# A change to a kernel

A Trainium2 kernel in raw Bass. Each change is traced through the code before it is run; then its result is given, and at the end why.

## The inputs

From the reference program:

~~~python
kernel_name = 'mk_seq_preln_d1_jaxref_r8_666f2c'
~~~

The reference program's inputs, by name, type and shape:

~~~text
L0_attn_x: float32 [4, 1024, 128]
L0_attn_q_w: float32 [128, 128]
L0_attn_k_w: float32 [128, 128]
L0_attn_v_w: float32 [128, 128]
L0_attn_o_w: float32 [128, 128]
L0_ffn_Wqkv: float32 [6, 128, 3072]
L0_ffn_q_scale: float32 [6, 64]
L0_ffn_k_scale: float32 [6, 64]
L0_ffn_Wo: float32 [6, 1024, 128]
L0_ffn_ln_g: float32 [6, 128]
L0_ffn_ln_b: float32 [6, 128]
L0_ffn_W1: float32 [6, 128, 682]
L0_ffn_b1: float32 [6, 682]
L0_ffn_W2: float32 [6, 341, 128]
L0_ffn_b2: float32 [6, 128]
~~~

## The kernel

This version passes the check below. Parts that the changes do not touch are left out, as marked.

~~~python
import numpy as np
import concourse.bass as bass
from concourse import mybir
from contextlib import ExitStack
F32 = mybir.dt.float32
F32R = mybir.dt.float32r
BF16 = mybir.dt.bfloat16
ALU = mybir.AluOpType
# ... lines 9 to 15 stand in the diff
    def __init__(self, x, wqkv, q_scale, w1, wo):
        self.B, self.L, self.D = x.shape
        self.depth = wqkv.shape[0]
        self.inner = wqkv.shape[2] // 3
# ... lines 20 to 28 left out
START = 1
# ... lines 30 to 32 left out
def inverse_root(dve, y, x, xh, t, source, floor, op, step, base):
    dve.tensor_scalar(x, source, floor, None, op).then_inc(step, 1)
    dve.wait_ge(step, START + base + 1)
    dve.tensor_scalar(y.bitcast(I32), x.bitcast(I32), -0.5, float(0x5f3759df), ALU.mult, ALU.add).then_inc(step, 1)
    dve.tensor_scalar(xh, x, -0.5, None, ALU.mult).then_inc(step, 1)
    dve.wait_ge(step, START + base + 3)
    for k in range(3):
        dve.tensor_tensor(t, y, y, ALU.mult).then_inc(step, 1)
        dve.wait_ge(step, START + base + 4 + 3 * k)
        dve.tensor_tensor(t, t, xh, ALU.mult).then_inc(step, 1)
        dve.wait_ge(step, START + base + 5 + 3 * k)
        dve.scalar_tensor_tensor(y, t, 1.5, y, ALU.add, ALU.mult).then_inc(step, 1)
        dve.wait_ge(step, START + base + 6 + 3 * k)
class TokenNorm:
    GROUP = 4
    def __init__(self, nc, ctx, name, x_all, ident, turned_ps):
        def sb(part, shape):
            return ctx.enter_context(nc.sbuf_tensor(f"{name}_{part}", shape, F32))
        self.sems = []
        def sem(part):
            self.sems.append(ctx.enter_context(nc.semaphore(f"{name}_{part}")))
            return self.sems[-1]
        n = self.GROUP
        self.x_all, self.ident, self.ps = x_all, ident, turned_ps
# ... lines 57 to 60 left out
        self.normed, self.turned = sem("normed"), sem("turned")
        self.gate = sem("gate")
    def vector(self, dve, t):
# ... lines 64 to 72 left out
        inverse_root(dve, r[:, 0, :], r[:, 1, :], r[:, 2, :], r[:, 3, :], self.mv[:, :, 1], 1e-5, ALU.add,
                     self.root_step, ROOT * t)
        dve.wait_ge(self.turned, START + t)
        for k in range(n):
            dve.tensor_scalar(self.xn[:, k, :], self.x_all[:, t * n + k, :], self.mv[:, k, 0:1],
                              r[:, 0, k:k + 1], ALU.subtract, ALU.mult).then_inc(self.normed, 1)
    def tensor(self, pe, t):
        n = self.GROUP
        pe.wait_ge(self.normed, START + n * (t + 1))
        for k in range(n):
            mm = pe.transpose(self.ps[:, k * P:(k + 1) * P], self.xn[:, k, :], self.ident[:, :])
        mm.then_inc(self.turned, 1)
def prepare(nc, g, x_all, va, ident, x, q_w, k_w, v_w, parts_d):
    B, L, D = g.B, g.L, g.D
    HA, HDA = g.a_heads, g.a_hd
    GT = 4 * P
    GROUPS = B * L // GT
    PER = L // GT
    ctx = ExitStack()
    with ctx:
        def sb(name, shape, dt=F32):
            return ctx.enter_context(nc.sbuf_tensor(name, shape, dt))
        def ps(name, shape):
            return ctx.enter_context(nc.psum_tensor(name, shape, F32))
        sems = []
        def sem(name):
            sems.append(ctx.enter_context(nc.semaphore(name)))
            return sems[-1]
# ... lines 101 to 139 left out
        def _(pe):
            pe.wait_ge(w_in, START + 48)
            with pe.Fori(0, GROUPS) as t:
# ... lines 143 to 148 left out
                for k in range(4):
                    mm = pe.matmul(p_v[:, k * P:(k + 1) * P], xnT[:, k * P:(k + 1) * P], w[:, 2, :], start=True, stop=True)
                mm.then_inc(v_done, 1)
        @block.scalar
        def _(act):
            act.wait_ge(va_pad, START + 1)
            with act.Fori(0, GROUPS) as t:
# ... lines 156 to 159 left out
                for i in range(2):
                    act.wait_ge(qk_done, START + 2 * t + i + 1)
                    act.activation(qkf[:, i, :], p_qk[:, i, :], ACT.Copy,
                                   scale=1.0 / float(np.sqrt(HDA)) if i == 0 else 1.0).then_inc(qkf_ok, 1)
# ... lines 164 to 183 left out
def hand_over(nc, g, x_all, hT, ident, x1_d):
    GT = 4 * P
    PER = g.L // GT
# ... lines 187 to 215 left out
def causal_attention(nc, g, x_all, va, ident, identb, cmask, o_w, parts_d, bias_d):
    B, L, D = g.B, g.L, g.D
    HA, HDA = g.a_heads, g.a_hd
    NB = L // P
    QUADS = HA // 4
    ROWS = 9 * HDA
    MROW = 96
# ... lines 223 to 226 left out
    with ctx:
        def sb(name, shape, dt=F32):
            return ctx.enter_context(nc.sbuf_tensor(name, shape, dt))
        def ps(name, shape):
            return ctx.enter_context(nc.psum_tensor(name, shape, F32))
        sems = []
        def sem(name):
            sems.append(ctx.enter_context(nc.semaphore(name)))
            return sems[-1]
# ... lines 236 to 254 left out
        maxed = sem("max_scores")
# ... lines 256 to 280 left out
        def _(sp):
            sp.dma_start(wo[:, :], o_w).then_inc(wo_in, 16)
            sp.wait_ge(stacks_clear, START + 1)
            def fill(b, q):
# ... lines 285 to 290 left out
                for a in range(3):
                    for c in range(3):
                        r = (a * 3 + c) * HDA
                        for i, (st, part) in enumerate(((qst, a), (kst, c))):
                            src = parts_d[b, i, part, 32 * q:32 * q + 32, :].rearrange("(h d) n -> d h n", d=HDA)
# ... lines 296 to 299 left out
            def max_rows(b, q):
                G = b * QUADS + q
                sp.wait_ge(m_step, START + 4 * (G + 1))
                for h in range(4):
                    for part in range(3):
                        dst = qst[MROW + part:MROW + part + 1, q % 2, h, :].rearrange("p (i n) -> p i n", n=P)
# ... lines 306 to 315 left out
        def _(pe):
            def max_piece(b, q, n):
# ... lines 318 to 329 left out
                mm = pe.matmul(out, qst[0:MROW, s, h, P * I:P * (I + 1)], kst[0:MROW, s, h, c0:c1],
                               start=True, stop=not diag)
                if diag:
                    mm = pe.matmul(out[:, c1 - c0 - P:c1 - c0], identb[:, :], cmask[:, :], start=False, stop=True)
# ... lines 334 to 339 left out
            def scores_t(b, q, k, h):
# ... lines 341 to 349 left out
                for J, at in PACKS[k]:
                    lo = J * P
                    while lo < L:
# ... lines 353 to 355 left out
                        mm = pe.matmul(p_exp[:, h % 2, o:o + hi - lo], kst[:, s, h, J * P:(J + 1) * P],
                                       qst[:, s, h, lo:hi], start=True, stop=not diag)
                        if diag:
                            mm = pe.matmul(p_exp[:, h % 2, o:o + P], cmask[:, :], identb[:, :],
                                           start=False, stop=True)
                        lo = hi
                mm.then_inc(st_done, 1)
            def pv(b, q, k):
# ... lines 364 to 370 left out
                for J, at in PACKS[k]:
                    for seg in range(2):
                        lo, hi = max(J * P, 512 * seg), 512 * (seg + 1)
                        if lo >= hi:
                            continue
                        for h in range(4):
                            o = at + lo - J * P
                            mm = pe.matmul(p_pv[32 * h:32 * h + HDA + 1, lo:hi], vc[:, J, 4 * q + h, :],
# ... lines 379 to 381 left out
            def turn_o(b, q):
                G = b * QUADS + q
                pe.wait_ge(ot_ok, START + G + 1)
                for i in range(NB):
                    mm = pe.transpose(p_pv[:, i * P:(i + 1) * P], ot[:, i * P:(i + 1) * P], ident[:, :])
                mm.then_inc(ot_turn, 1)
            def out_proj(b):
                pe.wait_ge(on_ok, START + QUADS * (b + 1))
                for i in range(NB):
                    mm = pe.transpose(p_pv[:, i * P:(i + 1) * P], on[:, i, :], ident[:, :])
                mm.then_inc(on_turn, 1)
                pe.wait_ge(onT_ok, START + b + 1)
                for i in range(NB):
                    mm = pe.matmul(p_pv[:, i * P:(i + 1) * P], onT[:, i * P:(i + 1) * P], wo[:, :], start=True, stop=True)
# ... lines 396 to 440 left out
        def _(dve):
            NPI = 4 * len(PIECES)
            def maxima(b, q):
# ... lines 444 to 456 left out
                dve.tensor_scalar(mrow[:, :], p_max[0:32, 0, 0:P], -1.0, None, ALU.mult).then_inc(m_read, 1)
# ... lines 458 to 465 left out
            def normalise(b, q):
                G = b * QUADS + q
                dve.wait_ge(ot_turn, START + G + 1)
                o = p_pv[:, :].rearrange("p (i h r) -> p i h r", h=4, r=32)
                dve.reciprocal(osum[:, :, :], o[:, :, :, HDA]).then_inc(o_rec, 1)
                dve.wait_ge(o_rec, START + G + 1)
                dve.wait_ge(on_turn, START + b)
                dve.tensor_tensor(on[:, :, 32 * q:32 * q + 32].rearrange("p i (h d) -> p i h d", d=HDA),
                                  o[:, :, :, 0:HDA], osum[:, :, :].unsqueeze(3).broadcast_to([P, NB, 4, HDA]),
                                  ALU.mult).then_inc(on_ok, 1)
# ... lines 476 to 479 left out
            with dve.Fori(0, B) as b:
# ... lines 481 to 484 left out
                for q in range(QUADS):
                    if q + 1 < QUADS:
# ... lines 487 to 490 left out
                dve.tensor_tensor(xb, xb, p_pv[:, :].rearrange("p (i n) -> p i n", n=P), ALU.add).then_inc(x1_ok, 1)
def deep_layers(nc, g, hT, ident, tabs, maskt, wqkv, qsc, ksc, wo, ln_g, ln_b, w1, b1, w2, b2):
    B, L, D = g.B, g.L, g.D
    NB, H, HD, CH, W, KEYS = g.blocks, g.heads, g.hd, g.chunks, g.window, g.keys
    HALF = HD // 2
    IN = g.inner
    FC = g.fchunks
# ... lines 498 to 500 left out
    PAIRS = H // 2
    QUADS = H // 4
    ctx = ExitStack()
    with ctx:
        def sb(name, shape, dt=F32):
            return ctx.enter_context(nc.sbuf_tensor(name, shape, dt))
        def ps(name, shape):
            return ctx.enter_context(nc.psum_tensor(name, shape, F32))
        sems = []
        def sem(name):
            sems.append(ctx.enter_context(nc.semaphore(name)))
            return sems[-1]
        wqkv_in = sb("wqkv_in", [P, 3 * IN])
        wqkv_hi = sb("wqkv_hi", [P, 3 * IN], F32R)
        wqkv_lo = sb("wqkv_lo", [P, 3 * IN], F32R)
        wo_in = sb("wo_in", [P, CH, D])
        wo_s = sb("wo_s", [P, CH, D])
# ... lines 518 to 524 left out
        scl_in = sb("scl_in", [P, 2, HD])
        rot = sb("rot", [P, 2, 2, NB, HD])
        xs_hi = sb("xs_hi", [P, L], F32R)
# ... lines 528 to 542 stand in the diff
        pr = sb("pr", [P, H, KEYS])
        nmax = sb("nmax", [P, H])
        psumr = sb("psumr", [P, H])
        rsum = sb("rsum", [P, H])
        pT = sb("pT", [P, H, P])
        pTp = sb("pTp", [P, H, W])
        oT = sb("oT", [P, CH, P])
# ... lines 550 to 560 left out
        pq = ps("pq", [P, 2, 2, 512])
        psc = ps("psc", [P, 2, 512])
        ptr = ps("ptr", [P, 2, 512])
# ... lines 564 to 570 left out
        xs_sem = sem("xs_split")
        proj = sem("projected")
        squared = sem("squared")
# ... lines 574 to 582 stand in the diff
        kcopy = sem("k_prev_copied")
        scored = sem("scored")
        maxed = sem("maxed")
# ... lines 586 to 591 left out
        o_ok = sem("o_ready")
        wod = sem("wo_done")
        resid = sem("attn_residual")
# ... lines 595 to 617 left out
        def _(sp):
            sp.wait_ge(pads, START + 1)
            with sp.Fori(0, g.depth) as l:
# ... lines 621 to 623 left out
                for s in range(2):
# ... lines 625 to 629 left out
                    for c in range(FC):
                        m = min(P, F - c * P)
                        sp.dma_start(vec_in[0:m, s * FC + c:s * FC + c + 1],
                                     b1v[l, s, c * P:c * P + m].unsqueeze(1)).then_inc(w_in, 16)
# ... lines 634 to 636 left out
                for i, t in enumerate((ln_g, ln_b, b2)):
                    sp.dma_start(vec_in[:, 2 * FC + i:2 * FC + i + 1], t[l].unsqueeze(1)).then_inc(w_in, 16)
                for i, t in enumerate((qsc, ksc)):
                    sp.dma_start(scl_in[:, i, :], t[l].partition_broadcast(P)).then_inc(w_in, 16)
        @block.tensor
# ... lines 642 to 667 stand in the diff
                        pe.wait_ge(evac, START + 8 * G + t - 1)
                    else:
# ... lines 670 to 684 stand in the diff
                for h in range(2):
                    if j == 0:
                        rhs = kT[:, p, W:W + P]
                        out = psc[:, p % 2, h * 256 + W:h * 256 + KEYS]
                    else:
                        rhs = kT[:, p, k0:k0 + KEYS]
                        out = psc[:, p % 2, h * 256:h * 256 + KEYS]
                    mm = pe.matmul(out, qTz[:, p, h, :], rhs, start=True, stop=True)
                mm.then_inc(scored, 1)
            def turn_p(n, j, q):
                G = n * NB + j
                pe.wait_ge(scaled, START + QUADS * G + q + 1)
                pe.wait_ge(evac, START + 8 * G + 4 + q - 1)
                for i in range(4):
                    mm = pe.transpose(ptr[:, q % 2, i * P:(i + 1) * P], pr[:, 4 * q + i, W:KEYS], ident[:, :])
                mm.then_inc(turned, 1)
            def values(n, j, q):
                G = n * NB + j
# ... lines 703 to 717 stand in the diff
                                       start=False, stop=True)
                if q % 2:
                    mm.then_inc(pvd, 1)
            def out_proj(n, j):
                G = n * NB + j
# ... lines 723 to 735 stand in the diff
                pe.matmul(pq[:, 0, 0, :], ones[:, :], fs[:, t * GT:(t + 1) * GT], start=True, stop=True).then_inc(f_mean, 1)
                pe.wait_ge(f_sq, START + M + 1)
                for k in range(GT // P):
                    mm = pe.matmul(pq[:, 0, 1, k:k + 1], csq[:, k * P:(k + 1) * P], ones[:, 0:1], start=True, stop=True)
                mm.then_inc(f_var, 1)
                pe.wait_ge(f_rstd, START + M + 1)
                pe.matmul(pq[:, 0, 1, :], one[:, :], rstd[:, :], start=True, stop=True).then_inc(f_spread, 1)
                pe.wait_ge(f_lo, START + M + 1)
                for c in range(FC):
                    for s in (1, 0):
                        out = pq[:, (c + 1) % 2, 1 - s, :]
# ... lines 747 to 753 left out
                pe.wait_ge(resid, START + (n + 1) * NB)
                pe.wait_ge(f_res, START + M)
                for c in range(FC):
                    pe.wait_ge(f_u, START + FC * M + c + 1)
                    mm = pe.matmul(psc[:, 1, :], w2_s[:, c, :], u[:, c, :], start=(c == 0), stop=(c == FC - 1))
                mm.then_inc(f_out, 1)
            pe.wait_ge(pads, START + 1)
            with pe.Fori(0, g.depth) as l:
                pe.wait_ge(w_dve, START + 5 * (l + 1))
                pe.wait_ge(w_pool, START + POOL_STEPS * (l + 1))
                pe.sem_inc(pe_gate, 1)
# ... lines 765 to 791 stand in the diff
        def _(act):
# ... lines 793 to 810 stand in the diff
                    if part == 0:
                        act.activation(qTz[0:64, 4 * half:4 * half + 4, 0, :], src[0:64], ACT.Copy)
                        op = act.activation(qTz[64:P, 4 * half:4 * half + 4, 1, :], src[64:P], ACT.Copy)
                    else:
                        o = W + (j % 2) * P
                        op = act.activation(kT[:, 4 * half:4 * half + 4, o:o + P], src, ACT.Copy)
                    op.then_inc(evac, 1)
                    if t == 1 and j % 2 == 0 and j > 0:
                        act.wait_ge(evac, START + 8 * G)
# ... lines 820 to 832 stand in the diff
                act.wait_ge(turned, START + 8 * G + 5 + q)
                act.activation(pT[:, 4 * q:4 * q + 4, :].rearrange("p h n -> p (h n)"), ptr[:, q % 2, :],
                               ACT.Copy).then_inc(evac, 1)
# ... lines 836 to 842 stand in the diff
                act.wait_ge(f_cen, START + M + 1)
                act.activation(csq[:, :], cen[:, :], ACT.Square).then_inc(f_sq, 1)
                act.wait_ge(f_xn, START + M + 1)
                act.activation(xg[:, :], xn[:, :], ACT.Identity, bias=vec[:, 2 * FC + 1:2 * FC + 2],
                               scale=vec[:, 2 * FC:2 * FC + 1]).then_inc(f_xg, 1)
                for c in range(FC):
                    act.wait_ge(f_gate, START + FC * M + c + 1)
                    act.activation(gl[:, c, :], pq[:, (c + 1) % 2, 0, :], ACT.Gelu,
                                   bias=vec[:, FC + c:FC + c + 1]).then_inc(f_gelu, 1)
            act.wait_ge(pads, START + 1)
            with act.Fori(0, g.depth) as l:
# ... lines 854 to 880 stand in the diff
        def _(dve):
            def sums(n, j, part):
                G = n * NB + j
                dve.wait_ge(squared, START + 2 * G + part + 1)
                dve.tensor_reduce(ss[:, part, :], sq[:, part, :].rearrange("p (h d) -> p h d", d=HD), X, ALU.add)\
                    .then_inc(summed, 1)
# ... lines 887 to 912 stand in the diff
                k0 = W if j == 0 else 0
                dve.sem_inc(dve_gate, 1)
                for h in range(2):
                    op = dve.tensor_tensor_reduce(pr[:, 2 * p + h, k0:KEYS], psc[:, p % 2, h * 256 + k0:h * 256 + KEYS],
# ... lines 917 to 922 stand in the diff
                if q == 0:
                    dve.wait_ge(scaled, START + QUADS * G)
                dve.reciprocal(rsum[:, 4 * q:4 * q + 4], psumr[:, 4 * q:4 * q + 4]).then_inc(recip, 1)
            def prev_turn(n, j, q):
                G = n * NB + j
                dve.wait_ge(scaled, START + QUADS * G + q + 1)
                if q == 0:
                    dve.wait_ge(pvd, START + 2 * G)
                dve.transpose(pTp[P - W:P, 4 * q:4 * q + 4, :], pr[0:W, 4 * q:4 * q + 4, 0:W]).then_inc(pprev, 1)
            def residual(n, b, j):
# ... lines 933 to 939 stand in the diff
                for s in range(2):
                    lo, off = 64 * s, 1 - s
                    dve.tensor_copy(xs_hi[lo:lo + 64, :], hT[lo:lo + 64, b, off:off + L]).then_inc(xs_sem, 1)
                dve.wait_ge(xs_sem, START + 4 * n + 2)
                for s in range(2):
                    lo, off = 64 * s, 1 - s
                    dve.tensor_tensor(xs_lo[lo:lo + 64, :], hT[lo:lo + 64, b, off:off + L],
                                      xs_hi[lo:lo + 64, :].bitcast(F32), ALU.subtract).then_inc(xs_sem, 1)
            def mlp(n, b, t):
# ... lines 949 to 951 left out
                dve.tensor_tensor(cen[:, :], fs[:, tok], pq[:, 0, 0, :], ALU.subtract).then_inc(f_cen, 1)
                dve.wait_ge(f_var, START + M + 1)
                inverse_root(dve, mroot[:, 0, :], mroot[:, 1, :], mroot[:, 2, :], mroot[:, 3, :],
                             pq[:, 0, 1, 0:GT // P], 1e-5, ALU.add, root_step, ROOT * M)
                for k in range(GT // P):
                    op = dve.tensor_scalar(rstd[:, k * P:(k + 1) * P], ident[:, :], mroot[:, 0, k:k + 1], None, ALU.mult)
# ... lines 958 to 961 left out
                dve.tensor_tensor(xn[:, :], cen[:, :], pq[:, 0, 1, :], ALU.mult).then_inc(f_xn, 1)
# ... lines 963 to 966 left out
                for c in range(FC):
                    dve.wait_ge(f_a, START + FC * M + c + 1)
                    dve.wait_ge(f_gelu, START + FC * M + c + 1)
                    dve.scalar_tensor_tensor(u[:, c, :], pq[:, (c + 1) % 2, 1, :], vec[:, c:c + 1], gl[:, c, :],
                                             ALU.add, ALU.mult).then_inc(f_u, 1)
                dve.wait_ge(f_out, START + M + 1)
                h = hT[:, b, 1 + t * GT:1 + (t + 1) * GT]
                dve.scalar_tensor_tensor(h, psc[:, 1, :], vec[:, 2 * FC + 2:2 * FC + 3], h,
                                         ALU.add, ALU.add).then_inc(f_res, 1)
# ... lines 976 to 984 left out
            with dve.Fori(0, g.depth) as l:
# ... lines 986 to 995 left out
                dve.sem_inc(w_used, 1)
                dve.wait_ge(w_pool, START + POOL_STEPS * (l + 1))
                dve.sem_inc(dve_gate, 1)
# ... lines 999 to 1037 stand in the diff
                    dve.tensor_copy(fs[64:P, :], hT[64:P, b, 0:L]).then_inc(fsh, 1)
                    for t in range(NG):
                        mlp(n, b, t)
        @block.gpsimd
        def _(pool):
            start_all(pool, sems)
            def scale_p(n, j, q):
                G = n * NB + j
                pool.wait_ge(recip, START + QUADS * G + q + 1)
                pool.wait_ge(exped, START + PAIRS * G + 2 * q + 2)
                k0 = W if j == 0 else 0
# ... lines 1049 to 1064 stand in the diff
                pool.wait_ge(f_out, START + NG * B * l)
                pool.wait_ge(rotated, START + 2 * NB * B * l)
                for i in range(2):
                    s = scl_in[:, i, :].rearrange("p (s d) -> p s d", s=2)
                    pool.tensor_tensor(rot[:, i, 0, :, :], tabs[:, i, 0, :, :],
                                       scl_in[:, i, :].unsqueeze(1).broadcast_to([P, NB, HD]),
                                       ALU.mult).then_inc(w_pool, 1)
                    for a in range(2):
                        o = slice(a * HALF, (a + 1) * HALF)
                        pool.tensor_tensor(rot[:, i, 1, :, o], tabs[:, i, 1, :, o],
                                           s[:, 1 - a, :].unsqueeze(1).broadcast_to([P, NB, HALF]),
                                           ALU.mult).then_inc(w_pool, 1)
                pool.tensor_copy(wo_s[:, :, :], wo_in[:, :, :]).then_inc(w_pool, 1)
                pool.tensor_copy(w2_s[:, :, :], w2_in[:, :, :]).then_inc(w_pool, 1)
                pool.wait_ge(w_pool, START + POOL_STEPS * (l + 1))
# ... lines 1080 to 1096 stand in the diff
    GROUPS = g.B * PER
    ctx = ExitStack()
    with ctx:
        x1 = ctx.enter_context(nc.sbuf_tensor("x1_back", [P, GROUPS, GT], F32))
        p_out = ctx.enter_context(nc.psum_tensor("p_out", [P, 2, GT], F32))
        loaded = ctx.enter_context(nc.semaphore("x1_loaded"))
        turned = ctx.enter_context(nc.semaphore("h_turned"))
        summed = ctx.enter_context(nc.semaphore("out_summed"))
# ... lines 1105 to 1107 left out
        def _(sp):
            sp.dma_start(x1[:, :, :].rearrange("p g n -> p (g n)"), x1_d.rearrange("p k d -> p (k d)")).then_inc(loaded, 16)
            for t in range(GROUPS):
                b, h = t // PER, t % PER
                sp.wait_ge(summed, t + 1)
# ... lines 1113 to 1116 left out
        def _(pe):
            for t in range(GROUPS):
                if t >= 2:
                    pe.wait_ge(summed, t - 1)
                for k in range(4):
                    o = 1 + (t % PER) * GT + k * P
                    mm = pe.transpose(p_out[:, t % 2, k * P:(k + 1) * P], hT[:, t // PER, o:o + P], ident[:, :])
                mm.then_inc(turned, 1)
        @block.vector
        def _(dve):
            dve.wait_ge(loaded, 16)
            for t in range(GROUPS):
                dve.wait_ge(turned, t + 1)
                dve.tensor_tensor(x1[:, t, :], x1[:, t, :], p_out[:, t % 2, :], ALU.add).then_inc(summed, 1)
def build(nc, x, q_w, k_w, v_w, o_w, wqkv, qsc, ksc, wo, ln_g, ln_b, w1, b1, w2, b2,
          identity, identity_b, causal, bias, window_mask, rotary, out):
    g = Geometry(x, wqkv, qsc, w1, wo)
    parts_d = nc.dram_tensor("qk_parts", [g.B, 2, 3, g.D, g.L], BF16, kind="Internal").ap()
    x1_d = nc.dram_tensor("x1_kept", [P, g.B * g.blocks, g.D], F32, kind="Internal").ap()
    ctx = ExitStack()
    with ctx:
        def sb(name, shape, dt=F32):
            return ctx.enter_context(nc.sbuf_tensor(name, shape, dt))
        hT = sb("h_t", [P, g.B, 1 + g.L])
        ident = sb("ident", [P, P])
# ... lines 1142 to 1145 left out
        with nc.Block() as block:
            @block.sync
            def _(sp):
                for dst, src in ((ident, identity), (identb, identity_b), (cmask, causal), (maskt, window_mask)):
                    sp.dma_start(dst[:, :], src).then_inc(consts, 16)
                sp.wait_ge(consts, 64)
        with ExitStack() as first:
            x_all = first.enter_context(nc.sbuf_tensor("x_all", [P, g.B * g.blocks, g.D], F32))
            va = first.enter_context(nc.sbuf_tensor("v_all", [P, g.B * g.blocks, g.a_heads, g.a_hd + 1], F32))
            prepare(nc, g, x_all, va, ident, x, q_w, k_w, v_w, parts_d)
            causal_attention(nc, g, x_all, va, ident, identb, cmask, o_w, parts_d, bias)
            hand_over(nc, g, x_all, hT, ident, x1_d)
        with ExitStack() as second:
# ... lines 1159 to 1165 left out
            deep_layers(nc, g, hT, ident, tabs, maskt, wqkv, qsc, ksc, wo, ln_g, ln_b, w1, b1, w2, b2)
# ... lines 1167 to 1188 left out
def _rotary(length, hd, window, qk_scale):
# ... lines 1190 to 1194 left out
    scale = np.tile(base[None, :] ** ((t - length // 2) / (window // 2))[:, None], (1, 2))
# ... lines 1196 to 1229 left out
~~~

## The check

Each version is built for the chip and then run in the instruction-level simulator with its race detector on. The run must end, and the outputs must be finite and agree with the reference within bounds. A version can fail by a data race, a semaphore race, a deadlock, NaN or inf, wrong values, a read of memory that it has not written, or a refusal by the build. The simulator fills memory that was never written with NaN and refuses most reads of bytes that still belong to an earlier tile.

## Change 1, to the kernel above

~~~diff
--- before.py
+++ after.py
@@ -9,7 +9,7 @@
 ACT = mybir.ActivationFunctionType
 X = mybir.AxisListType.X
 P = 128
-MASKED = -1e37
+MASKED = -1e26
 ROOT = 12
 I32 = mybir.dt.int32
 class Geometry:
@@ -528,15 +528,17 @@
         xs_lo = sb("xs_lo", [P, L], F32R)
         sq = sb("sq", [P, 2, IN])
         ss = sb("ss", [P, 2, H])
-        rn = sb("rn", [P, 2, H])
+        rn = sb("rn", [P, 2, 2, H])
+        nrq = sb("nrq", [P, 2, H])
+        bias = sb("bias", [P, H])
         nx = sb("nx", [P, 2, H])
         nxh = sb("nxh", [P, 2, H])
         nt = sb("nt", [P, 2, H])
         mroot = sb("mroot", [P, 4, GT // P])
         one = sb("one", [P, P])
-        qk = sb("qk", [P, 2, IN])
-        qkc = sb("qkc", [P, 2, IN])
-        qks = sb("qks", [P, 2, IN])
+        byc = sb("byc", [P, 2, IN])
+        bys = sb("bys", [P, 2, IN])
+        qkr = sb("qkr", [P, 2, IN])
         v_s = sb("v_s", [P, 3, IN])
         qTz = sb("qTz", [P, CH, 2, P])
         kT = sb("kT", [P, CH, W + 2 * P])
@@ -574,9 +576,9 @@
         summed = sem("squares_summed")
         norm_step = sem("norm_step")
         root_step = sem("mlp_root_step")
-        normed = sem("normed")
-        cosd = sem("cos_done")
-        sind = sem("sin_done")
+        rot_mul = sem("rotary_products")
+        added = sem("k_added")
+        biased = sem("bias_ready")
         rotated = sem("rotated")
         turned = sem("turned")
         evac = sem("turn_evac")
@@ -642,26 +644,24 @@
         def _(pe):
             def project(n, j, part):
                 G = n * NB + j
-                bank = part % 2
-                if part == 0:
+                if part == 0 and j > 0:
+                    pe.wait_ge(resid, START + G - 1)
+                if part == 1:
                     pe.wait_ge(v_ok, START + G)
-                if part == 1:
-                    pe.wait_ge(normed, START + 2 * G)
-                    pe.wait_ge(squared, START + 2 * G)
                 if part == 2:
-                    pe.wait_ge(normed, START + 2 * G + 1)
-                    pe.wait_ge(squared, START + 2 * G + 1)
+                    pe.wait_ge(rot_mul, START + 2 * G + 2)
+                    pe.wait_ge(squared, START + 2 * G + 2)
                 tok = slice(j * P, (j + 1) * P)
                 for c in range(IN // 512):
                     col = slice(part * IN + c * 512, part * IN + (c + 1) * 512)
-                    out = pq[:, bank, c, :]
+                    out = pq[:, min(part, 1), c, :]
                     pe.matmul(out, xs_hi[:, tok], wqkv_hi[:, col], start=True, stop=False)
                     pe.matmul(out, xs_hi[:, tok], wqkv_lo[:, col], start=False, stop=False)
                     mm = pe.matmul(out, xs_lo[:, tok], wqkv_hi[:, col], start=False, stop=True)
                 mm.then_inc(proj, 1)
-            def turn_qk(n, j):
-                G = n * NB + j
-                for t in range(4):
+            def turn_qk(n, j, which):
+                G = n * NB + j
+                for t in which:
                     part, half = t // 2, t % 2
                     pe.wait_ge(rotated, START + 2 * G + part + 1)
                     if t >= 2:
@@ -670,15 +670,14 @@
                         pe.wait_ge(evac, START + 8 * G)
                     for c in range(4):
                         s = (half * 4 + c) * P
-                        mm = pe.transpose(ptr[:, t % 2, c * P:(c + 1) * P], qkc[:, part, s:s + P], ident[:, :])
+                        mm = pe.transpose(ptr[:, t % 2, c * P:(c + 1) * P], qkr[:, part, s:s + P], ident[:, :])
                     mm.then_inc(turned, 1)
             def scores(n, j, p):
                 G = n * NB + j
                 if p == 0:
                     pe.wait_ge(evac, START + 8 * G + 4)
                     pe.wait_ge(kcopy, START + n * (NB // 2 - 1) + j // 2)
-                    pe.wait_ge(resid, START + G)
-                    pe.wait_ge(o_ok, START + 2 * G)
+                    pe.wait_ge(maxed, START + PAIRS * G)
                 if p >= 2:
                     pe.wait_ge(maxed, START + PAIRS * G + p - 1)
                 k0 = (j % 2) * P
@@ -703,15 +702,16 @@
                 pe.wait_ge(evac, START + 8 * G + 5 + q)
                 if q == 0:
                     pe.wait_ge(v_ok, START + G + 1)
-                if q % 2 == 0:
-                    pe.wait_ge(maxed, START + PAIRS * G + PAIRS - 1 + q // 2)
+                if q == 0 and j + 2 < NB:
+                    pe.wait_ge(rot_mul, START + 2 * G + 5)
+                    pe.wait_ge(squared, START + 2 * G + 5)
                 if j > 0:
                     pe.wait_ge(pprev, START + n * (QUADS * (NB - 1)) + QUADS * (j - 1) + q + 1)
                 for i in range(4):
                     h = 4 * q + i
                     lo = 64 * (h % 2)
                     c = h // 2 % 4
-                    out = psc[lo:lo + 64, q // 2, c * P:(c + 1) * P]
+                    out = pq[lo:lo + 64, 0, q // 2, c * P:(c + 1) * P]
                     mm = pe.matmul(out, v_s[:, j % 3, h * HD:(h + 1) * HD], pT[:, h, :], start=True, stop=(j == 0))
                     if j > 0:
                         mm = pe.matmul(out[:, 0:W], v_s[:, (j - 1) % 3, h * HD:(h + 1) * HD], pTp[:, h, :],
@@ -723,13 +723,13 @@
                 for c in range(CH):
                     if c % 4 == 0:
                         pe.wait_ge(o_ok, START + 2 * G + 1 + c // 4)
-                    mm = pe.matmul(psc[:, 0, 0:P], wo_s[:, c, :], oT[:, c, :], start=(c == 0), stop=(c == CH - 1))
+                    mm = pe.matmul(pq[:, 0, 0, 0:P], wo_s[:, c, :], oT[:, c, :], start=(c == 0), stop=(c == CH - 1))
                 mm.then_inc(wod, 1)
             def mlp(n, t):
                 M = n * NG + t
                 if t == 0:
                     pe.wait_ge(v_ok, START + (n + 1) * NB)
-                    pe.wait_ge(normed, START + 2 * NB * (n + 1))
+                    pe.wait_ge(resid, START + (n + 1) * NB)
                 else:
                     pe.wait_ge(f_u, START + FC * M)
                 pe.wait_ge(fsh, START + n + 1)
@@ -765,27 +765,27 @@
                 with pe.Fori(0, B) as b:
                     n = l * B + b
                     pe.wait_ge(xs_sem, START + 4 * n + 4)
-                    for i in range(NB + 1):
-                        if i < NB:
-                            project(n, i, 0)
+                    for i in range(-1, NB + 1):
+                        if i + 1 < NB:
+                            project(n, i + 1, 0)
+                            project(n, i + 1, 1)
                         if i >= 1:
-                            turn_qk(n, i - 1)
-                            for p in range(4):
-                                scores(n, i - 1, p)
-                        if i < NB:
-                            project(n, i, 1)
+                            turn_p(n, i - 1, 0)
+                            for q in range(1, QUADS):
+                                turn_p(n, i - 1, q)
+                                values(n, i - 1, q - 1)
+                            values(n, i - 1, QUADS - 1)
+                        if 0 <= i < NB:
+                            turn_qk(n, i, (0, 1))
                         if i >= 1:
-                            for p in range(4, 8):
-                                scores(n, i - 1, p)
-                        if i < NB:
-                            project(n, i, 2)
-                        if i >= 1:
-                            for q in range(QUADS):
-                                turn_p(n, i - 1, q)
-                                if q:
-                                    values(n, i - 1, q - 1)
-                            values(n, i - 1, QUADS - 1)
                             out_proj(n, i - 1)
+                        if 0 <= i < NB:
+                            turn_qk(n, i, (2, 3))
+                        if i + 1 < NB:
+                            project(n, i + 1, 2)
+                        if 0 <= i < NB:
+                            for p in range(PAIRS):
+                                scores(n, i, p)
                     for t in range(NG):
                         mlp(n, t)
         @block.scalar
@@ -793,18 +793,17 @@
             def square(n, j, part):
                 G = n * NB + j
                 act.wait_ge(proj, START + 3 * G + part + 1)
-                if part == 0:
-                    act.wait_ge(summed, START + 2 * G)
+                act.wait_ge(summed, START + 2 * G)
                 act.activation(sq[:, part, :], pq[:, part, :, :].rearrange("p a n -> p (a n)"),
                                ACT.Square).then_inc(squared, 1)
             def keep_v(n, j):
                 G = n * NB + j
                 act.wait_ge(proj, START + 3 * G + 3)
-                act.activation(v_s[:, j % 3, :], pq[:, 0, :, :].rearrange("p a n -> p (a n)"),
+                act.activation(v_s[:, j % 3, :], pq[:, 1, :, :].rearrange("p a n -> p (a n)"),
                                ACT.Copy).then_inc(v_ok, 1)
-            def keep_qk(n, j):
-                G = n * NB + j
-                for t in range(4):
+            def keep_qk(n, j, which):
+                G = n * NB + j
+                for t in which:
                     part, half = t // 2, t % 2
                     act.wait_ge(turned, START + 8 * G + t + 1)
                     src = ptr[:, t % 2, :].rearrange("p (c n) -> p c n", c=4)
@@ -820,13 +819,13 @@
                         act.activation(kT[:, :, 0:W], kT[:, :, 2 * P:2 * P + W], ACT.Copy).then_inc(kcopy, 1)
             def exps(n, j, p):
                 G = n * NB + j
-                act.wait_ge(maxed, START + PAIRS * G + p + 1)
+                act.wait_ge(biased, START + PAIRS * G + p + 1)
                 if p == 0:
                     act.wait_ge(recip, START + QUADS * G)
                 k0 = W if j == 0 else 0
                 for h in (2 * p, 2 * p + 1):
-                    op = act.activation(pr[:, h, k0:KEYS], pr[:, h, k0:KEYS], ACT.Exp, bias=nmax[:, h:h + 1],
-                                        scale=-1.0, accum_out=psumr[:, h:h + 1])
+                    op = act.activation(pr[:, h, k0:KEYS], pr[:, h, k0:KEYS], ACT.Exp, bias=bias[:, h:h + 1],
+                                        scale=nrq[:, j % 2, h:h + 1], accum_out=psumr[:, h:h + 1])
                 op.then_inc(exped, 1)
             def keep_p(n, j, q):
                 G = n * NB + j
@@ -836,7 +835,7 @@
             def keep_o(n, j, c):
                 G = n * NB + j
                 act.wait_ge(pvd, START + 2 * G + c + 1)
-                act.activation(oT[:, 4 * c:4 * c + 4, :].rearrange("p h n -> p (h n)"), psc[:, c, :],
+                act.activation(oT[:, 4 * c:4 * c + 4, :].rearrange("p h n -> p (h n)"), pq[:, 0, c, :],
                                ACT.Copy).then_inc(o_ok, 1)
             def mlp(n, t):
                 M = n * NG + t
@@ -854,27 +853,26 @@
                 act.wait_ge(w_dve, START + 5 * (l + 1))
                 with act.Fori(0, B) as b:
                     n = l * B + b
-                    for i in range(NB + 1):
+                    for i in range(-1, NB + 1):
+                        if i + 1 < NB:
+                            square(n, i + 1, 0)
                         if i >= 1:
-                            keep_qk(n, i - 1)
-                        if i < NB:
-                            square(n, i, 0)
+                            keep_p(n, i - 1, 0)
+                            keep_p(n, i - 1, 1)
+                        if i + 1 < NB:
+                            square(n, i + 1, 1)
                         if i >= 1:
-                            for p in range(4):
-                                exps(n, i - 1, p)
-                        if i < NB:
-                            square(n, i, 1)
-                        if i >= 1:
-                            for p in range(4, 8):
-                                exps(n, i - 1, p)
-                        if i < NB:
-                            keep_v(n, i)
-                        if i >= 1:
-                            for q in range(QUADS):
-                                keep_p(n, i - 1, q)
-                                if q == 2:
-                                    keep_o(n, i - 1, 0)
+                            keep_p(n, i - 1, 2)
+                            keep_o(n, i - 1, 0)
+                            keep_p(n, i - 1, 3)
                             keep_o(n, i - 1, 1)
+                        if 0 <= i < NB:
+                            keep_qk(n, i, range(4))
+                        if i + 1 < NB:
+                            keep_v(n, i + 1)
+                        if 0 <= i < NB:
+                            for p in range(PAIRS):
+                                exps(n, i, p)
                     for t in range(NG):
                         mlp(n, t)
         @block.vector
@@ -887,26 +885,23 @@
             def norms(n, j):
                 G = n * NB + j
                 dve.wait_ge(summed, START + 2 * G + 2)
-                flat = [t[:, :, :].rearrange("p a h -> p (a h)") for t in (rn, nx, nxh, nt, ss)]
-                inverse_root(dve, *flat, 1e-24, ALU.max, norm_step, ROOT * G)
-            def norm(n, j, part):
-                G = n * NB + j
-                dve.wait_ge(sind, START + 2 * G + part - 1 + 0) if part else dve.wait_ge(sind, START + 2 * G)
-                dve.tensor_tensor(qk[:, part, :].rearrange("p (h d) -> p h d", d=HD),
+                flat = [t.rearrange("p a h -> p (a h)") for t in (rn[:, j % 2, :, :], nx[:, :, :], nxh[:, :, :],
+                                                                  nt[:, :, :], ss[:, :, :])]
+                inverse_root(dve, *flat, 1e-24, ALU.max, norm_step, (ROOT + 1) * G)
+                dve.tensor_scalar(nrq[:, j % 2, :], rn[:, j % 2, 0, :], -1.0, None, ALU.mult).then_inc(norm_step, 1)
+            def rotary_products(n, j, part):
+                G = n * NB + j
+                dve.wait_ge(proj, START + 3 * G + part + 1)
+                dve.wait_ge(rotated, START + 2 * G)
+                src = pq[:, part, :, :].rearrange("p a (h s d) -> p (a h) s d", s=2, d=HALF)
+                dst = bys[:, part, :].rearrange("p (h s d) -> p h s d", s=2, d=HALF)
+                for s in range(2):
+                    t = rot[:, part, 1, j, s * HALF:(s + 1) * HALF].unsqueeze(1).broadcast_to([P, H, HALF])
+                    dve.tensor_tensor(dst[:, :, s, :], src[:, :, 1 - s, :], t, ALU.mult)
+                dve.tensor_tensor(byc[:, part, :].rearrange("p (h d) -> p h d", d=HD),
                                   pq[:, part, :, :].rearrange("p a (h d) -> p (a h) d", d=HD),
-                                  rn[:, part, :].unsqueeze(2).broadcast_to([P, H, HD]), ALU.mult).then_inc(normed, 1)
-            def times_cos(n, j, part):
-                G = n * NB + j
-                dve.wait_ge(normed, START + 2 * G + part + 1)
-                dve.wait_ge(turned, START + 8 * G - 8 + 2 * (part + 1)) if j > 0 else None
-                dve.tensor_tensor(qkc[:, part, :].rearrange("p (h d) -> p h d", d=HD),
-                                  qk[:, part, :].rearrange("p (h d) -> p h d", d=HD),
-                                  rot[:, part, 0, j, :].unsqueeze(1).broadcast_to([P, H, HD]), ALU.mult).then_inc(cosd, 1)
-            def add_sin(n, j, part):
-                G = n * NB + j
-                dve.wait_ge(cosd, START + 2 * G + part + 1)
-                dve.wait_ge(sind, START + 2 * G + part + 1)
-                dve.tensor_tensor(qkc[:, part, :], qkc[:, part, :], qks[:, part, :], ALU.add).then_inc(rotated, 1)
+                                  rot[:, part, 0, j, :].unsqueeze(1).broadcast_to([P, H, HD]),
+                                  ALU.mult).then_inc(rot_mul, 1)
             def smax(n, j, p):
                 G = n * NB + j
                 dve.wait_ge(scored, START + PAIRS * G + p + 1)
@@ -917,6 +912,10 @@
                                                   maskt[:, k0:KEYS], -1.0, 3e38, ALU.add, ALU.min,
                                                   nmax[:, 2 * p + h:2 * p + h + 1])
                 op.then_inc(maxed, 1)
+                dve.wait_ge(maxed, START + PAIRS * G + p + 1)
+                dve.wait_ge(norm_step, START + (ROOT + 1) * (G + 1))
+                dve.tensor_tensor(bias[:, 2 * p:2 * p + 2], nmax[:, 2 * p:2 * p + 2],
+                                  rn[:, j % 2, 0, 2 * p:2 * p + 2], ALU.mult).then_inc(biased, 1)
             def reciprocal(n, j, q):
                 G = n * NB + j
                 dve.wait_ge(exped, START + PAIRS * G + 2 * q + 2)
@@ -933,7 +932,7 @@
                 G = n * NB + j
                 dve.wait_ge(wod, START + G + 1)
                 dve.tensor_tensor(hT[:, b, 1 + j * P:1 + (j + 1) * P], hT[:, b, 1 + j * P:1 + (j + 1) * P],
-                                  psc[:, 0, 0:P], ALU.add).then_inc(resid, 1)
+                                  pq[:, 0, 0, 0:P], ALU.add).then_inc(resid, 1)
             def shifted(n, b):
                 dve.wait_ge(f_res, START + NG * n)
                 dve.sem_inc(dve_gate, 1)
@@ -999,39 +998,27 @@
                 with dve.Fori(0, B) as b:
                     n = l * B + b
                     shifted(n, b)
-                    for i in range(NB + 1):
+                    for i in range(-1, NB + 1):
                         if i >= 1:
-                            for p in range(4):
-                                smax(n, i - 1, p)
-                        if i < NB:
-                            sums(n, i, 0)
-                        if i >= 1:
-                            for p in range(4, 8):
-                                smax(n, i - 1, p)
-                            for q in range(2):
-                                reciprocal(n, i - 1, q)
-                        if i < NB:
-                            sums(n, i, 1)
-                            norms(n, i)
-                            norm(n, i, 0)
-                            norm(n, i, 1)
-                        if i >= 1:
-                            for q in range(2, QUADS):
-                                reciprocal(n, i - 1, q)
-                            if i - 1 > 0:
-                                for q in range(2):
-                                    prev_turn(n, i - 1, q)
-                        if i < NB:
-                            times_cos(n, i, 0)
+                            reciprocal(n, i - 1, 2)
+                            reciprocal(n, i - 1, 3)
+                        if i + 1 < NB:
+                            rotary_products(n, i + 1, 0)
+                            rotary_products(n, i + 1, 1)
                         if i - 1 > 0:
-                            for q in range(2, QUADS):
+                            for q in range(QUADS):
                                 prev_turn(n, i - 1, q)
-                        if i < NB:
-                            add_sin(n, i, 0)
-                            times_cos(n, i, 1)
-                            add_sin(n, i, 1)
+                        if i + 1 < NB:
+                            sums(n, i + 1, 0)
+                            sums(n, i + 1, 1)
+                            norms(n, i + 1)
                         if i >= 1:
                             residual(n, b, i - 1)
+                        if 0 <= i < NB:
+                            for p in range(PAIRS):
+                                smax(n, i, p)
+                            reciprocal(n, i, 0)
+                            reciprocal(n, i, 1)
                     dve.wait_ge(resid, START + (n + 1) * NB)
                     dve.sem_inc(dve_gate, 1)
                     dve.tensor_copy(fs[0:64, :], hT[0:64, b, 1:1 + L])
@@ -1049,16 +1036,24 @@
                 v = pr[:, 4 * q:4 * q + 4, k0:KEYS]
                 pool.tensor_tensor(v, v, rsum[:, 4 * q:4 * q + 4].unsqueeze(2).broadcast_to([P, 4, KEYS - k0]),
                                    ALU.mult).then_inc(scaled, 1)
-            def times_sin(n, j, part):
-                G = n * NB + j
-                pool.wait_ge(normed, START + 2 * G + part + 1)
-                pool.wait_ge(rotated, START + 2 * G + part - 1) if part else pool.wait_ge(rotated, START + 2 * G)
-                src = qk[:, part, :].rearrange("p (h s d) -> p h s d", s=2, d=HALF)
-                dst = qks[:, part, :].rearrange("p (h s d) -> p h s d", s=2, d=HALF)
-                for s in range(2):
-                    t = rot[:, part, 1, j, s * HALF:(s + 1) * HALF].unsqueeze(1).broadcast_to([P, H, HALF])
-                    op = pool.tensor_tensor(dst[:, :, s, :], src[:, :, 1 - s, :], t, ALU.mult)
-                op.then_inc(sind, 1)
+            def rotate_q(n, j):
+                G = n * NB + j
+                pool.wait_ge(rot_mul, START + 2 * G + 1)
+                if j > 0:
+                    pool.wait_ge(turned, START + 8 * (G - 1) + 2)
+                pool.tensor_tensor(qkr[:, 0, :], byc[:, 0, :], bys[:, 0, :], ALU.add).then_inc(rotated, 1)
+            def rotate_k(n, j):
+                G = n * NB + j
+                pool.wait_ge(rot_mul, START + 2 * G + 2)
+                pool.tensor_tensor(byc[:, 1, :], byc[:, 1, :], bys[:, 1, :], ALU.add).then_inc(added, 1)
+                pool.wait_ge(added, START + G + 1)
+                pool.wait_ge(norm_step, START + (ROOT + 1) * (G + 1))
+                if j > 0:
+                    pool.wait_ge(turned, START + 8 * (G - 1) + 4)
+                pool.tensor_tensor(qkr[:, 1, :].rearrange("p (h d) -> p h d", d=HD),
+                                   byc[:, 1, :].rearrange("p (h d) -> p h d", d=HD),
+                                   rn[:, j % 2, 1, :].unsqueeze(2).broadcast_to([P, H, HD]),
+                                   ALU.mult).then_inc(rotated, 1)
             pool.wait_ge(pads, START + 1)
             with pool.Fori(0, g.depth) as l:
                 pool.wait_ge(w_in, START + 16 * LOADS * (l + 1))
@@ -1080,17 +1075,13 @@
                 pool.sem_inc(w_used, 1)
                 with pool.Fori(0, B) as b:
                     n = l * B + b
-                    for i in range(NB + 1):
-                        if i < NB:
-                            times_sin(n, i, 0)
+                    for i in range(-1, NB + 1):
                         if i >= 1:
-                            for q in range(2):
+                            for q in range(QUADS):
                                 scale_p(n, i - 1, q)
-                        if i < NB:
-                            times_sin(n, i, 1)
-                        if i >= 1:
-                            for q in range(2, QUADS):
-                                scale_p(n, i - 1, q)
+                        if i + 1 < NB:
+                            rotate_q(n, i + 1)
+                            rotate_k(n, i + 1)
 def finish(nc, g, hT, ident, x1_d, out):
     GT = 4 * P
     PER = g.L // GT
~~~

### Trace

1. Hunks in order.
- `MASKED` becomes -1e26.
- `rn` gains a two-deep `j % 2` axis. `nrq` and `bias` are new, and `qk/qkc/qks` become `byc/bys/qkr`.
- Semaphores `normed/cosd/sind` go; `rot_mul/added/biased` come.
- PE `project`: part 0 uses `pq[:, 0]`, parts 1 and 2 use `pq[:, 1]`, with new waits on `resid`, `v_ok`, `rot_mul`, `squared`.
- `turn_qk` takes `which` and reads `qkr`. `scores` waits `maxed` in place of `resid` and `o_ok`.
- `values` and `out_proj` move from `psc` to `pq[:, 0]`. The `mlp` entry waits `resid`.
- The PE, ACT, DVE and Pool loops run `range(-1, NB + 1)` in a new order.
- ACT: `exps` uses `bias` and `nrq`; `keep_v` and `keep_o` read other banks.
- DVE: `norms` adds an op, `rotary_products` is new, `smax` adds the bias product, `residual` reads `pq`.
- Pool: `rotate_q`, `rotate_k`.

2. Mask and scaling. Does a masked score overflow? The floor is 1e-24, so `rn` reaches about 1e12, and 1e26 times 1e12 is 1e38, below the fp32 limit near 3.4e38. The exponent is -rn·pr + nmax·rn, that is rn·(s − max), so the maths holds for an unnormalised q. The new `MASKED` is what makes this fit.

3. Counts of `norm_step`. `inverse_root` increments 1 + 2 + 9 = 12 times and ends by waiting START + base + 12. The added `nrq` op makes 13 per block, matching base `(ROOT + 1) * G` and the waits `START + (ROOT + 1) * (G + 1)`. The `nrq` op reads `rn` after that last wait, so its same-engine read is guarded.

4. Operands and space. `nrq[:, j % 2, h:h + 1]` and `bias[:, h:h + 1]` are [P,1] operands, which ACTIVATE takes for scale and bias. Each DVE product in `rotary_products` has one PSUM input and one SBUF input. Pool touches SBUF only. Three [P,2,IN] buffers replace three; the growth is a few hundred bytes.

5. Slot reuse of `rn`, `nrq`, `bias`. For block j, `rotary_products` waits `rotated` START + 2G, so `rotate_k` of every earlier block has read `rn`. DVE passed `reciprocal(j-2, 3)`, which waits all eight `exped` of j-2, before it writes that `nrq` slot. `smax(i)` comes after `reciprocal(i-1, 3)`, so `bias` is free. All three close on those waits.

6. `byc/bys/qkr`. Pool waits `rot_mul` before reading. The unincremented `bys` writes come earlier on DVE, a strict FIFO, than the `byc` op that increments. `rotate_k`'s in-place add is fenced by `added`. `qkr` part 0 is rewritten only after `turned` START + 8(G-1) + 2, part 1 after + 4. These match the turn order.

7. Can ACT and DVE read one PSUM bank together? `square` and `rotary_products` both wait only on `proj` and both read `pq[:, part]`; nothing orders one after the other. In the removed `norm`, the read came after `norm_step`, hence after `squared`. The Trainium skill's PSUM page says that two engines on one bank and quadrant at once collide, reads against reads included. So this is a chip hazard. Whether the simulator's race detector counts two reads is not shown, and it depends on the schedule. It stays open.

8. Now the PE loop with the new `resid` wait:
`if part == 0 and j > 0: pe.wait_ge(resid, START + G - 1)`.
The only printed increment is in `residual`, one per block, after `wod` START + G + 1. Its count is as in `dve.wait_ge(resid, START + (n + 1) * NB)`: START + m means that m residuals are done.
Take n = 0, so G = j.
- Trip i = -1: `project(0,0)` has j = 0, no wait; `project(0,1)`; then `project(0,2)` (block 0, part 2).
- Trip i = 0: block 1 part 0 waits START + 0, met. Then `turn_qk(0)`, part 2 of block 1, `scores(0)`. There is no `out_proj`, since it needs i >= 1.
- Trip i = 1: block 2 part 0 waits START + 2 - 1 = START + 1. One residual must have finished.

9. Can residual 0 finish before that? DVE's trip i = 1 runs `residual(n, b, 0)`, which waits `wod` START + 1. `wod` is raised by `out_proj(n, i - 1)` with i = 1, which stands in the same PE trip after `project(n, i + 1, 0)`. PE's semaphore wait blocks its later instructions; the reorder that the tensor engine page grants only pulls LDWEIGHTS ahead and keeps matmuls in program order. So `out_proj(0)` cannot issue, `wod` stays at START, and `resid` stays at START.

10. Is the index perhaps satisfied by another reading? `values` waits `rot_mul` START + 2G + 5 for j = i - 1, which is the part-0 product of block j + 2 = i + 1. That confirms that projection of block i + 1 is meant to precede `values(i - 1)` and `out_proj(i - 1)` in one trip. The last residual that can precede it is i - 2, a count of G - 2, while the line asks for G - 1. `start_all` raises the semaphores to START before use; left-out lines show no other name raising `resid`, and an extra increment would break the printed `(n + 1) * NB` wait. The mismatch is real on every schedule.

11. The other engines at that point. ACT's trip i = 1 begins with `square(n, 2, 0)`, waiting `proj` of block 2. DVE passes two reciprocals, then stops in `rotary_products(n, 2, 0)` on the same `proj`. Pool can do `scale_p(0)`, then stops in `rotate_q` on `rot_mul`. None of them can release PE.

12. Remaining places. `project` part 1 waits `v_ok` START + G, so the previous v has left `pq[:, 1]`. Part 2 waits `rot_mul` and `squared` START + 2G + 2, so k has been read by both engines. `scores` p = 0 and 1 wait all earlier `maxed`; `psc` bank 1 after an MLP is covered by `f_res` through `shifted` and `xs_sem`. `pr` is rewritten by `smax(i)` only after `scored(i)`, which PE raises behind the transposes of i - 1. These close.

13. Weighing. The circular wait of steps 8 to 10 is certain, reached in the first batch of the first layer at trip i = 1. The shared-bank read of step 7 comes earlier in time but is only a possible report. The forecast is a deadlock: PE waits on `resid`, DVE cannot raise it without `wod`, and `wod` stands behind PE's own wait.

Verdict before the run: it deadlocks (chance of passing: 4 in 100).

### Result

The version failed with a data race.

~~~text
PsumBankConflict: PSUM bank conflict (core 0): Activation READ(pq) and the earlier DVE READ(pq) both use PSUM bank 0, partitions 0-31, and nothing orders them: the earlier instruction is DVE instruction #1375 and engine Activation is only synchronized with DVE instructions through #1374.
Prior Instruction I-7012 : DVE TensorTensor wait:S[rotated]>=R[DVE_tmp_7009] out=[dt.float32@bys_set:[[2048, 128], [64, 16], [1, 32]]] in=[dt.float32@pq_set+32:[[2048, 128], [64, 16], [1, 32]], dt.float32@rot_set+512:[[2048, 128], [0, 16], [1, 32]]] op=AluOpType.mult 
Current Instruction I-6103 : ACT Activation wait:S[squares_summed]>=R[Activation_tmp_6100] out=[dt.float32@sq_set:[[2048, 128], [1, 1024]]] in=[dt.float32@pq_set:[[2048, 128], [1, 1024]], 0, 1, 0] func=ActivationFunctionType.Square  update:S[squared]++1
~~~

## Trying a fix

Step 7 names this fault: I-7012 is the first `rotary_products` multiply, I-6103 is `square`, both reading `pq` bank 0 after `proj` alone. A `squared` wait orders them. Steps 8 to 10 give the count `resid` must ask for, G - 2, from j = 2 onward.

~~~diff
--- before.py
+++ after.py
@@ -645,6 +645,6 @@
             def project(n, j, part):
                 G = n * NB + j
-                if part == 0 and j > 0:
-                    pe.wait_ge(resid, START + G - 1)
+                if part == 0 and j > 1:
+                    pe.wait_ge(resid, START + G - 2)
                 if part == 1:
                     pe.wait_ge(v_ok, START + G)
@@ -893,4 +893,5 @@
                 G = n * NB + j
                 dve.wait_ge(proj, START + 3 * G + part + 1)
+                dve.wait_ge(squared, START + 2 * G + part + 1)
                 dve.wait_ge(rotated, START + 2 * G)
                 src = pq[:, part, :, :].rearrange("p a (h s d) -> p (a h) s d", s=2, d=HALF)
~~~

Every DVE read of a projected bank now follows that part's `square`. The new wait for part 1 stands behind `keep_p` 0 and 1, which need only reciprocals of the previous trip, `scale_p` and `turn_p`, so no circle forms. The lowered count covers residual j - 3, the last reader of `pq[:, 0, 0]`, and can be met before `out_proj`. The main risk is a race or wait further on that the early stop hid. Chance of passing: 82 in 100.

The patched version passed the check.

The run confirms that both hunks together pass, though not on a chip; neither was tested alone. The patch cures the fault and gives up overlap of the two engines' reads within one part. "after `proj` alone" omits the `summed` and `rotated` waits, which cover earlier blocks. "need only reciprocals" is false: `turn_p` 0 also stands behind `project(i + 1, 0)` and `project(i + 1, 1)`, which wait for `resid` and `v_ok`. The previous trip supplies both, so no circle forms.

## Why change 1 failed

The deciding rule is in the message and on the Trainium skill's PSUM page: two engines on one bank and quadrant need an order, reads included. The former kernel had it through a chain: `sums` waited for `squared`, `norms` for `summed`, and `norm` read `pq` only after that. That page measured ScalarE and VectorE reads colliding with wrong data, so a chip would be harmed when the two overlap.

The trace in hindsight. Step 7 reached the exact pair, then left it open: "Whether the simulator's race detector counts two reads is not shown, and it depends on the schedule". The check asks whether anything orders two accesses, which the printed waits answer without a schedule. Its "both wait only on `proj`" also leaves out the `summed` and `rotated` waits, which do not order this pair. Step 13 repeated the error by ranking the pair below the `resid` wait as "only a possible report", although it conceded that the pair comes earlier. Trip i = -1 precedes trip i = 1.

Steps 8 to 10 recount correctly. That deadlock is a second fault by the code, but no run showed it: the conflict ended the first run, and the patch mended both together. In the patched version block 2 asks for no residual of its own batch, and block 3 asks for one, which the previous trip supplies.

To carry over. When a change lets two engines access the same PSUM bank and quadrant, reads included, look for a wait, direct or through a chain, that puts one access after the other's completion; a shared wait on the producer does not order two reads.
